# A change to a kernel

A Trainium2 kernel in raw Bass. Each change is traced through the code before it is run; then its result is given, and at the end why.

## The inputs

From the reference program:

~~~python
kernel_name = 'mk_perceiver_d4_seqx_r4_c803b6'
~~~

The reference program's inputs, by name, type and shape:

~~~text
x: float32 [2, 256, 256]
ctx_1024: float32 [2, 4096, 256]
L0_xattn_Wk: float32 [256, 256]
L0_xattn_Wv: float32 [256, 256]
L0_xattn_bv: float32 [256]
L0_xattn_Wq: float32 [256, 256]
L0_xattn_bq: float32 [256]
L0_xattn_Wo: float32 [256, 256]
L0_xattn_bo: float32 [256]
L0_attn_Wq: float32 [256, 256]
L0_attn_bq: float32 [256]
L0_attn_Wk: float32 [256, 256]
L0_attn_bk: float32 [256]
L0_attn_Wv: float32 [256, 256]
L0_attn_bv: float32 [256]
L0_attn_dist_emb: float32 [1023, 16]
L0_ffn_w_router: float32 [256, 8]
L0_ffn_w_up: float32 [7, 256, 1024]
L0_ffn_w_gate: float32 [7, 256, 1024]
L0_ffn_w_down: float32 [7, 1024, 256]
L0_ffn_ws_up: float32 [256, 1024]
L0_ffn_ws_gate: float32 [256, 1024]
L0_ffn_ws_down: float32 [1024, 256]
L1_xattn_ln_m_g: float32 [256]
L1_xattn_ln_m_b: float32 [256]
L1_xattn_ln_l_g: float32 [256]
L1_xattn_ln_l_b: float32 [256]
L1_xattn_Wq: float32 [256, 1024]
L1_xattn_Wkv: float32 [256, 2048]
L1_xattn_Wout: float32 [1024, 256]
L1_attn_Wq: float32 [256, 256]
L1_attn_Wk: float32 [256, 256]
L1_attn_Wv: float32 [256, 256]
L1_attn_Wo: float32 [256, 256]
L1_attn_Wbet: float32 [256, 16]
L1_attn_Wf: float32 [256, 16]
L1_attn_norm_w: float32 [256]
L1_ffn_Wg: float32 [256, 8]
L1_ffn_bg: float32 [8]
L1_ffn_W1: float32 [8, 256, 1024]
L1_ffn_b1: float32 [8, 1024]
L1_ffn_W2: float32 [8, 1024, 256]
L1_ffn_b2: float32 [8, 256]
L2_xattn_Wq: float32 [256, 256]
L2_xattn_bq: float32 [256]
L2_xattn_Wk: float32 [256, 256]
L2_xattn_bk: float32 [256]
L2_xattn_Wv: float32 [256, 256]
L2_xattn_bv: float32 [256]
L2_xattn_Wo: float32 [256, 256]
L2_xattn_bo: float32 [256]
L2_attn_ln1_g: float32 [256]
L2_attn_ln1_b: float32 [256]
L2_attn_Wqkv: float32 [256, 768]
L2_attn_bqkv: float32 [768]
L2_attn_Wo: float32 [256, 256]
L2_attn_bo: float32 [256]
L2_attn_ln2_g: float32 [256]
L2_attn_ln2_b: float32 [256]
L2_attn_W1: float32 [256, 1024]
L2_attn_b1: float32 [1024]
L2_attn_W2: float32 [1024, 256]
L2_attn_b2: float32 [256]
L2_ffn_expert_embeddings: float32 [8, 256]
L2_ffn_first_linear: float32 [8, 512, 256]
L2_ffn_second_linear: float32 [8, 256, 512]
L3_xattn_Wq: float32 [256, 256]
L3_xattn_bq: float32 [256]
L3_xattn_Wk: float32 [256, 256]
L3_xattn_bk: float32 [256]
L3_xattn_Wv: float32 [256, 256]
L3_xattn_bv: float32 [256]
L3_xattn_Wo: float32 [256, 256]
L3_xattn_bo: float32 [256]
L3_attn_W_in: float32 [1024, 256]
L3_attn_conv_w: float32 [512, 4]
L3_attn_conv_b: float32 [512]
L3_attn_W_x: float32 [96, 512]
L3_attn_W_dt: float32 [512, 64]
L3_attn_b_dt: float32 [512]
L3_attn_A_log: float32 [512, 16]
L3_attn_D_param: float32 [512]
L3_attn_W_out: float32 [256, 512]
L3_ffn_gate_w: float32 [16, 256]
L3_ffn_ws_in: float32 [256, 256]
L3_ffn_vs_in: float32 [256, 256]
L3_ffn_ws_out: float32 [256, 256]
L3_ffn_e_win: float32 [16, 256, 128]
L3_ffn_e_vin: float32 [16, 256, 128]
L3_ffn_e_wout: float32 [16, 128, 256]
~~~

## The kernel

This version passes the check below. Parts that the changes do not touch are left out, as marked.

~~~python
import itertools
from contextlib import ExitStack, contextmanager
import numpy as np
import concourse.bass as bass
from concourse import mybir
ALU = mybir.AluOpType
ACT = mybir.ActivationFunctionType
F32 = mybir.dt.float32
BF16 = mybir.dt.bfloat16
U32 = mybir.dt.uint32
AX = mybir.AxisListType.X
P = 128
B = 2
S = 256
D = 256
KC = D // P
T = B * S
TT = T // P
QT = S // P
CTX = 4096
NH = 16
# ... lines 22 to 31 left out
def stage(nc, *names, repeated=False):
# ... lines 33 to 35 left out
    with ExitStack() as held:
        sems = [held.enter_context(nc.semaphore(n, num=row[i])) for i, n in enumerate(names)]
        with nc.Block(no_gpsimd_drain=True) as block:
            yield (block, *sems)
# ... lines 40 to 50 left out
class Tensors:
# ... lines 52 to 57 left out
    def sb(self, name, shape, dt=F32):
        return self.held.enter_context(self.nc.sbuf_tensor(name, shape, dt))
    def sem(self, name):
        return self.held.enter_context(self.nc.semaphore(name, num=next(NUMBERS["now"].lasting)))
    def ps(self, name, shape, dt=F32):
        return self.held.enter_context(self.nc.psum_tensor(name, shape, dt))
# ... lines 64 to 202 left out
def project_residual(nc, k, srcT, w, name, chunks=KC, bias=None, held=None):
    with Tensors(nc) as t, stage(nc, name + "_load", name + "_mm", name + "_sum") as (block, load, mm, summed):
# ... lines 205 to 223 left out
        def _(dve):
            if bias is not None:
                dve.wait_ge(here, loads)
                for i in range(TT):
                    last = nc.vector.tensor_tensor(k.X[:, i, :], k.X[:, i, :], br[:, :], ALU.add)
# ... lines 229 to 233 left out
def context_attention_one_head(nc, k, d):
    KT = CTX // P
    STEPS = KT // 2
    NB = CTX // 512
    NP = QT * NB
# ... lines 239 to 241 left out
    with Tensors(nc) as t:
# ... lines 243 to 256 left out
        with Tensors(nc) as u:
# ... lines 258 to 262 left out
            bv = u.sb("l0_bv", [P, KC])
# ... lines 264 to 271 left out
            def fetch_more(sp):
# ... lines 273 to 276 left out
                sp.dma_start(bv[:, :], d["L0x_bv"]).then_inc(more_load, 16)
# ... lines 278 to 281 left out
            with Tensors(nc) as v, stage(nc, "l0q_mm", "l0q_ev", "l0q_spread", "l0q_vo_mm") as (block, mm, ev, spread, vo_mm):
# ... lines 283 to 323 left out
                def _(dve):
# ... lines 325 to 331 left out
                    for c in range(KC):
                        nc.vector.tensor_copy(bvs[:, c, :], bv[:, c:c + 1].broadcast_to([P, P])).then_inc(spread, 1)
# ... lines 334 to 336 left out
        with Tensors(nc) as u, stage(nc, *["l0_" + n for n in names]) as (block, *sems):
            (casts, peaks, peak_read, diag, scored, exps, averaged, divided, normed, stat, var, root, rooted, norm, turned, copied,
             stored0, stored1) = sems
            stored = (stored0, stored1)
            pk = u.sb("l0_pk", [P, B, QT, NB])
            mx = u.sb("l0_mx", [P, B, QT])
# ... lines 343 to 350 left out
            psm = u.ps("l0_psm", [P, 2, 512])
            pss = u.ps("l0_pss", [P, 2, 2, S])
# ... lines 353 to 355 left out
            def _(sp):
# ... lines 357 to 365 left out
                for x in range(4):
# ... lines 367 to 369 left out
                    sp.wait_ge(averaged, STEPS // 4 * (x + 1))
# ... lines 371 to 378 left out
            def _(pool):
                pool.wait_ge(peaks, NP)
# ... lines 381 to 384 left out
            def _(pe):
                def peak(b, n):
# ... lines 387 to 391 left out
                    if NP * b + n >= 2:
                        pe.wait_ge(peak_read, NP * b + n - 1)
# ... lines 394 to 397 left out
                def scores(b, s):
# ... lines 399 to 403 left out
                    if a >= 2:
                        pe.wait_ge(exps, a - 1)
# ... lines 406 to 413 left out
                    m.then_inc(scored, 1)
                def average(a):
                    b, s = divmod(a, STEPS)
                    pe.wait_ge(exps, a + 1)
# ... lines 418 to 426 left out
                    m.then_inc(averaged, 1)
                def turn(b, q):
# ... lines 429 to 450 left out
            def _(dve):
                def read(b, n):
                    dve.wait_ge(peaks, NP * b + n + 1)
                    nc.vector.reduce_max(pk[:, b, n % QT, n // QT:n // QT + 1], psm[:, n % 2, :], AX).then_inc(peak_read, 1)
                def diagonal(b):
                    dve.wait_ge(peak_read, NP * (b + 1))
                    nc.vector.reduce_max(mx[:, b, :], pk[:, b, :, :], AX).then_inc(normed, 1)
# ... lines 458 to 483 left out
                def divide(b):
                    dve.wait_ge(averaged, STEPS * (b + 1))
# ... lines 486 to 507 left out
            def _(act):
# ... lines 509 to 516 left out
                for a in range(B * STEPS):
                    b, s = divmod(a, STEPS)
                    act.wait_ge(scored, a + 1)
                    if a >= 2:
                        act.wait_ge(averaged, a - 1)
                    nc.scalar.activation(pr[:, a % 2, :, :], pss[:, a % 2, :, :], ACT.Exp, scale=SCALE).then_inc(exps, 1)
# ... lines 523 to 592 left out
class NarrowContext:
# ... lines 594 to 597 left out
    SEMS = "c_here0 c_here1 c_here2 c_here3 mm read1 read2 read3 v_mm v_ev part1 part2 out0 out1 out2 v_out0 v_out1 v_out2".split()
# ... lines 599 to 604 left out
        for pre in self.LAYERS:
# ... lines 606 to 614 left out
        for l, pre in enumerate(self.LAYERS):
            sp.dma_start(self.bias[:, l, :], self.d[pre + "_b2"][0][:, 1, :]).then_inc(self.w_here[l], 16)
            sp.dma_start(self.w[:, l, :, :, :], self.d[pre + "_w3"][0][:, 1:3]).then_inc(self.w_here[l], 16)
def context_share(nc, k, d, cx, first, last, sems):
    (c_here0, c_here1, c_here2, c_here3, mm, read1, read2, read3, v_mm, v_ev, part1, part2, out0, out1, out2, v_out0, v_out1, v_out2) = sems
    c_here, outs, v_outs = (c_here0, c_here1, c_here2, c_here3), (out0, out1, out2), (v_out0, v_out1, v_out2)
    CRING, SRING, CHUNK, PER = cx.CRING, cx.SRING, cx.CHUNK, cx.PER
    mine = cx.PIECES[first:last]
    N = len(mine)
# ... lines 624 to 626 left out
    class Share:
        turns = TILES + 2
        @staticmethod
        def load(sp, q):
            b, l, j = mine[q]
            if q >= CRING:
                sp.wait_ge(mm, KC * (q - CRING + 1))
                if with_values(q - CRING + 1):
                    sp.wait_ge(v_mm, PER // 2 * with_values(q - CRING + 1))
# ... lines 636 to 641 left out
        def transfers(sp):
            for q in range(N):
# ... lines 644 to 648 left out
                if b == 1:
                    y = with_values(q)
                    sp.wait_ge(v_ev, PER // 2 * (y + 1))
# ... lines 652 to 663 left out
        def products(pe, weights=()):
            def keys(n):
                q, m = divmod(n, KC)
                l = mine[q][1]
                if weights and m == 0 and (q == 0 or l != mine[q - 1][1]):
                    pe.wait_ge(weights[l], 32)
                if m == 0:
                    pe.wait_ge(c_here[q % CRING], 16 * (q // CRING + 1))
                if n >= 4:
                    pe.wait_ge(read3, n - 3)
                for c in range(KC):
                    i = nc.tensor.matmul(cx.psk[:, n % 4, :], cx.w[:, l, 0, c, m * P:(m + 1) * P], cx.cT[:, q % CRING, c, :],
                                         start=(c == 0), stop=(c == KC - 1), skip_group_check=True)
                i.then_inc(mm, 1)
            def values(n):
                q, r = divmod(n, PER // 2)
                l = mine[q][1]
                y = PER // 2 * with_values(q) + r
                if y >= 2:
                    pe.wait_ge(v_ev, y - 1)
                for h in range(2):
                    kt = 2 * r + h
                    for c in range(KC):
                        i = nc.tensor.matmul(cx.psv[:, y % 2, h * D:(h + 1) * D], cx.cT[:, q % CRING, c, kt * P:(kt + 1) * P], cx.w[:, l, 1, c, :],
                                             start=(c == 0), stop=(c == KC - 1))
                i.then_inc(v_mm, 1)
            def subtract(n, part):
                q, m = divmod(n, KC)
                pe.wait_ge((read1, read2)[part], n + 1)
                nc.tensor.matmul(cx.psk[:, n % 4, :], k.less[:, :], cx.kst[:, q % SRING, m, part, :], start=False, stop=True,
                                 skip_group_check=True).then_inc((part1, part2)[part], 1)
            for n in range(TILES + 2):
                if n < TILES:
                    keys(n)
                    if mine[n // KC][0] == 1:
                        values(n)
                if 1 <= n <= TILES:
                    subtract(n - 1, 0)
                if n >= 2:
                    subtract(n - 2, 1)
        @staticmethod
        def reads(act, n):
# ... lines 706 to 710 left out
            if n < TILES:
# ... lines 712 to 715 left out
                if mine[q][0] == 1:
                    y = with_values(q)
                    act.wait_ge(v_mm, PER // 2 * y + r + 1)
                    if r == 0 and y >= SRING:
                        act.wait_ge(v_outs[y % SRING], 16 * (y // SRING))
                    nc.scalar.copy(cx.vst[:, y % SRING, 2 * r:2 * r + 2, :, 0:HD16],
                                   cx.psv[:, (PER // 2 * y + r) % 2, :].rearrange("p (t h e) -> p t h e", t=2, h=NH)).then_inc(v_ev, 1)
# ... lines 723 to 727 left out
def narrow_attention(nc, k, d, pre, KPd, Vd, OT):
    hd, UH, NU, VW, RING = HD16, 4, 4, HD16 + 1, 4
    STEPS = CTX // P
    SCALE = float(hd) ** -0.5
    UNITS = B * NU
    NJ = CTX // 512
    NP = UH * QT * NJ
    SLOTS, AHEAD, LATE = 32, 12, 4
    ROW_SLOT = 28
    CHUNK, CRING, SRING = 512, 4, 3
    NCH, PER = CTX // CHUNK, CHUNK // P
    NV = STEPS // 2
    KPART = (0, 1, 0, 1, 0, 2)
# ... lines 741 to 750 stand in the diff
        bias = u.sb(pre + "_b", [P, KC])
        wv = u.sb(pre + "_wv", [P, KC, D])
        cT = u.sb(pre + "_vcT", [P, CRING, KC, CHUNK])
        vst = u.sb(pre + "_vvst", [P, SRING, PER, NH, VW])
        pick_in = u.sb(pre + "_pick_in", [P, 4, P])
        pick = u.sb(pre + "_pick", [P, 4, P], BF16)
        bv = u.sb(pre + "_bv", [P, NU])
        sel = u.sb(pre + "_sel", [P, P])
        qp = u.sb(pre + "_qp", [P, 3, KC, T], BF16)
        QM = u.sb(pre + "_QM", [P, NU, 2, T], BF16)
        QS = u.sb(pre + "_QS", [P, NH, T], BF16)
        KH = u.sb(pre + "_KH", [P, 2, CTX], BF16)
        KS = u.sb(pre + "_KS", [P, 2, UH, CTX], BF16)
        V = u.sb(pre + "_V", [P, 2, STEPS, UH * VW])
        pk = u.sb(pre + "_pk", [P, 2, UH * QT, NJ])
        mx = u.sb(pre + "_mx", [P, 2, UH * QT], BF16)
        pr = u.sb(pre + "_pr", [P, RING, UH, S])
        rec = pick_in[:, :, :].rearrange("p (n x) q -> p n (x q)", n=2)
        pss = u.ps(pre + "_pss", [P, 4, 512])
        psm = u.ps(pre + "_psm", [P, 3, 512])
        pso = u.ps(pre + "_pso", [P, 512])
        def where(n):
# ... lines 773 to 778 stand in the diff
            return (m, i, i + NP // SLOTS) if m < UNITS else (m, 0, 0)
        @block.sync
        def _(sp):
            def stack(n, which=range(3)):
                b, c, half = where(n)
                of_half = KPd[b, c][:, 64 * half:64 * half + 64, :].rearrange("x (r h) n -> r x (h n)", h=UH)
                into = KS[:, n % 2, :, :].rearrange("p h n -> p (h n)")
                for x in which:
                    parts = (of_half[:, 0:2], of_half[:, 0:2], of_half[:, 0:3:2])[x]
                    sp.dma_start(into[2 * hd * x:2 * hd * (x + 1)], parts).then_inc(ks_in[n % 2], 16)
            def values(n):
                b, x = divmod(n, NU)
                sp.dma_start(V[:, n % 2, :, :], Vd[b][:, :, x * UH * VW:(x + 1) * UH * VW]).then_inc(v_in[n % 2], 16)
            def leading(n):
                b, c, half = where(n)
                for x in range(2):
                    sp.dma_start(KH[64 * x:64 * x + 64, n % 2, :], KPd[b, c][0][64 * half:64 * half + 64]).then_inc(kh_in[n % 2], 16)
            def context(j):
                if j >= CRING:
                    sp.wait_ge(v_mm, PER // 2 * (j - CRING + 1))
                sp.dma_start(cT[:, j % CRING, :, :], d["ctxT"][0][:, :, j * CHUNK:(j + 1) * CHUNK]).then_inc(c_here[j % CRING], 16)
            sp.dma_start(w[:, :, :], d[pre + "_w3"][0][:, 0]).then_inc(w_here, 16)
            sp.dma_start(bias[:, :], d[pre + "_b2"][0][:, 0, :]).then_inc(w_here, 16)
            sp.dma_start(pick_in[:, :, :], d["peak_pick"]).then_inc(w_here, 16)
# ... lines 803 to 815 stand in the diff
            for j in range(NCH):
                if j + CRING < NCH:
                    context(j + CRING)
                sp.wait_ge(v_ev, PER // 2 * (j + 1))
                sp.dma_start(Vd[0][:, j * PER:(j + 1) * PER, :],
                             vst[:, j % SRING, :, :, :].rearrange("p t h e -> p t (h e)")).then_inc(v_outs[j % SRING], 16)
                if NCH - CRING <= j < NCH - 1:
                    stack(0, [j - NCH + CRING])
# ... lines 824 to 828 left out
            for n in range(UNITS - 2):
                sp.wait_ge(peak, n + 1)
                leading(n + 2)
                sp.wait_ge(scored, STEPS * (n + 1))
                stack(n + 2)
                sp.wait_ge(averaged, STEPS * (n + 1))
                values(n + 2)
        @block.gpsimd
        def _(pool):
            nc.gpsimd.memset(vst[:, :, :, :, hd:VW], 1.0).then_inc(ones_in, 1)
            pool.wait_ge(ones_in, 1)
            pool.wait_ge(sel_in, 1)
            nc.gpsimd.memset(KS[ONE:ONE + 1, 0, :, :], 1.0).then_inc(ones_rows, 1)
            pool.wait_ge(ones_rows, 1)
            nc.gpsimd.memset(KS[ONE:ONE + 1, 1, :, :], 1.0).then_inc(ones_rows, 1)
        @block.tensor
        def _(pe):
            taken = [0]
            rows_out = {}
            def claim():
                x = taken[0]
                taken[0] += 1
# ... lines 851 to 863 stand in the diff
                    j, qt, h = peak_of(i)
                    for r, x in enumerate((claim(), claim())):
                        nc.tensor.matmul(psm[:, x % 3, :], QM[64 * r:64 * r + 64, y, h, b * S + qt * P:b * S + (qt + 1) * P],
                                         KH[64 * r:64 * r + 64, n % 2, j * 512:(j + 1) * 512], start=True, stop=True).then_inc(turn, 1)
            def picked(i):
                y, h = divmod(i, 2)
                if i >= 4 and i % 2:
                    pe.wait_ge(masked_more, (i - 3) // 2)
                elif i >= 4:
                    pe.wait_ge(masked, i // 2 + 1)
                elif i >= 2:
                    pe.wait_ge(masked, i - 1)
                nc.tensor.matmul(pss[:, 2 + i % 2, :], pick[:, 2 * (y % 2) + h, :], qp[:, 0, y // 2, :], start=True, stop=True).then_inc(sel_mm, 1)
            def rows(n):
                pe.wait_ge(peak, n + 1)
                for e in range(2):
                    x = claim()
                    for h in range(2):
                        for qt in range(QT):
                            hq = (2 * e + h) * QT + qt
                            i = nc.tensor.matmul(psm[ONE:ONE + 1, x % 3, h * S + qt * P:h * S + (qt + 1) * P], mx[:, n % 2, hq:hq + 1],
                                                 k.less[:, :], start=True, stop=True)
                    i.then_inc(turn, 1)
                rows_out[n] = taken[0]
            def denominators(n):
                x = claim()
                b, y = divmod(n, NU)
                pe.wait_ge(o_copied, n + 1)
                nc.tensor.matmul(psm[:, x % 3, 0:S], sel[:, :], OT[:, y, b * S:(b + 1) * S], start=True, stop=True).then_inc(turn, 1)
            def scores(n, s):
                b = n // NU
                a = n * STEPS + s
                if s == 0:
                    pe.wait_ge(turn_read, rows_out[n])
                    pe.wait_ge(ks_in[n % 2], 16 * 3 * (n // 2 + 1))
                    if n < 2:
                        pe.wait_ge(ones_rows, n + 1)
                if a >= 2:
                    pe.wait_ge(exps, a - 1)
                for h in range(UH):
                    i = nc.tensor.matmul(pss[:, 2 * (a % 2) + h // 2, h % 2 * S:(h % 2 + 1) * S], KS[0:ONE + 1, n % 2, h, s * P:(s + 1) * P],
                                         QS[0:ONE + 1, n % NU * UH + h, b * S:(b + 1) * S], start=True, stop=True)
                i.then_inc(scored, 1)
            def average(n, s):
                a = n * STEPS + s
                pe.wait_ge(exps, a + 1)
                if s == 0:
                    pe.wait_ge(v_in[n % 2], 16 * (n // 2 + 1))
                    if n >= 1:
                        pe.wait_ge(o_copied, n)
# ... lines 914 to 916 left out
                i.then_inc(averaged, 1)
            def first_values(n, h):
                j, r = divmod(n, PER // 2)
                if h == 0:
                    if r == 0:
                        pe.wait_ge(c_here[j % CRING], 16 * (j // CRING + 1))
                    if n >= 2:
                        pe.wait_ge(v_ev, n - 1)
                for c in range(KC):
                    kt = 2 * r + h
                    i = nc.tensor.matmul(pss[:, 2 + n % 2, h * D:(h + 1) * D], cT[:, j % CRING, c, kt * P:(kt + 1) * P], wv[:, c, :],
                                         start=(c == 0), stop=(c == KC - 1))
                if h == 1:
                    i.then_inc(v_mm, 1)
            keep_busy(nc, k, psm[:, 2, 0:P], 14)
            pe.wait_ge(w_here, 48)
            for m in range(KC):
                for c in range(KC):
                    i = nc.tensor.matmul(pss[:, m, :], w[:, c, m * P:(m + 1) * P], k.NT[:, c, :], start=(c == 0), stop=(c == KC - 1),
                                         skip_group_check=True)
                i.then_inc(q_mm, 1)
            for part in range(2):
                for m in range(KC):
                    pe.wait_ge(q_act, KC * part + m + 1)
                    nc.tensor.matmul(pss[:, m, :], k.less[:, :], qp[:, part, m, :], start=False, stop=True,
                                     skip_group_check=True).then_inc((part1, part2)[part], 1)
            pe.wait_ge(sel_in, 1)
# ... lines 944 to 950 stand in the diff
                    pe.wait_ge(masked, NU + 1)
# ... lines 952 to 958 stand in the diff
            products(1, LATE, AHEAD)
            pe.wait_ge(cleared, 1)
            pe.wait_ge(qs_in, 16 * len(QPART))
            pe.wait_ge(v_ev, NV)
            for n in range(UNITS):
                for x in range(SLOTS):
                    if x % 2 == 0:
# ... lines 966 to 971 left out
                    products(*of_slot(n, x))
# ... lines 973 to 975 left out
                    elif x == 0 and n >= 1:
# ... lines 977 to 981 left out
            keep_busy(nc, k, pss[:, 0, 0:P], 10)
        @block.scalar
        def _(act):
            act.wait_ge(w_here, 48)
            for part in range(3):
                for m in range(KC):
                    act.wait_ge((q_mm, part1, part2)[part], m + 1)
                    nc.scalar.activation(qp[:, part, m, :], pss[:, m, :], ACT.Identity, bias=bias[:, m:m + 1]).then_inc(q_act, 1)
            for i in range(3, 2 * NU, 2):
                act.wait_ge(sel_mm, i + 1)
                nc.scalar.copy(QM[:, i // 2, 1, :], pss[:, 3, :]).then_inc(masked_more, 1)
            act.wait_ge(ones_in, 1)
            for n in range(NV):
                j, r = divmod(n, PER // 2)
                act.wait_ge(v_mm, n + 1)
                if r == 0 and j >= SRING:
                    act.wait_ge(v_outs[j % SRING], 16 * (j // SRING))
                nc.scalar.copy(vst[:, j % SRING, 2 * r:2 * r + 2, :, 0:hd],
                               pss[:, 2 + n % 2, :].rearrange("p (t h e) -> p t h e", t=2, h=NH)).then_inc(v_ev, 1)
            for a in range(UNITS * STEPS):
                act.wait_ge(scored, a + 1)
                if a >= RING:
                    act.wait_ge(averaged, a - RING + 1)
                nc.scalar.activation(pr[:, a % RING, :, :].rearrange("p h q -> p (h q)"),
                                     pss[:, 2 * (a % 2):2 * (a % 2) + 2, :].rearrange("p x q -> p (x q)"), ACT.Exp, scale=SCALE).then_inc(exps, 1)
        @block.vector
        def _(dve):
            links, taken = [0], [0]
            def link(i):
                links[0] += 1
                i.then_inc(chain, 1)
                dve.wait_ge(chain, links[0])
            def written():
                x = taken[0]
                taken[0] += 1
                dve.wait_ge(turn, x + 1)
                return x
            def read_peaks(n, first, last):
                for i in range(first, last):
                    j, qt, h = peak_of(i)
                    x = written()
                    nc.vector.reduce_max(pk[:, n % 2, h * QT + qt, j:j + 1], psm[:, x % 3, :], AX).then_inc(turn_read, 1)
# ... lines 1024 to 1029 stand in the diff
                    x = written()
                    if n == 0:
                        dve.wait_ge(qs_in, 16 * len(QPART))
                    nc.vector.tensor_copy(QS[ONE:ONE + 1, h0 + 2 * e:h0 + 2 * e + 2, b * S:(b + 1) * S],
                                          psm[ONE:ONE + 1, x % 3, :].rearrange("p (h q) -> p h q", h=2)).then_inc(turn_read, 1)
            def copy_out(n):
                b, y = divmod(n, NU)
                dve.wait_ge(averaged, STEPS * (n + 1))
                nc.vector.tensor_copy(OT[:, y, b * S:(b + 1) * S], pso[:, 0:S]).then_inc(o_copied, 1)
            def normalize(n):
                b, y = divmod(n, NU)
                part = OT[:, y, b * S:(b + 1) * S]
                x = written()
                nc.vector.reciprocal(rec[:, n % 2, :], psm[:, x % 3, 0:S]).then_inc(turn_read, 1)
                dve.wait_ge(turn_read, x + 1)
                link(nc.vector.tensor_tensor(rec[:, n % 2, :], part, rec[:, n % 2, :], ALU.mult))
                nc.vector.tensor_scalar(part, rec[:, n % 2, :], bv[:, y:y + 1], None, ALU.add)
            nc.vector.memset(pso[:, :], 0.0).then_inc(cleared, 1)
            dve.wait_ge(w_here, 48)
            nc.vector.tensor_copy(pick[:, :, :], pick_in[:, :, :]).then_inc(sel_in, 1)
            for x in range(2):
                dve.wait_ge(sel_mm, x + 1)
                nc.vector.tensor_copy(QM[:, 0, x, :], pss[:, 2 + x, :]).then_inc(masked, 1)
# ... lines 1053 to 1059 stand in the diff
            for n in range(UNITS):
                for x in range(SLOTS):
                    if x == 1 and n >= 1:
                        copy_out(n - 1)
                    if n == UNITS - 1 and x % 4 == 2 and x // 4 < UNITS - 1:
                        normalize(x // 4)
                    if x == ROW_SLOT and n + 1 < UNITS:
                        take_rows(n + 1)
                    read_peaks(*of_slot(n, x))
# ... lines 1069 to 1078 left out
def cross_layouts(a, i, rows, cols, spread):
# ... lines 1080 to 1084 left out
    a["sum_rows"] = np.ascontiguousarray((r[:, None] // 32 == r // 32) & (r[:, None] % 32 == HD16), dtype=np.float32)
# ... lines 1086 to 1088 left out
    def by_head(v):
        wide = np.zeros((NH, 32, v.shape[-1]), np.float32)
        wide[:, 0:HD16] = v.reshape(NH, HD16, -1)
        return wide.reshape(NH * 32, -1)
    for n, pre in (("L2_xattn_", "L2x"), ("L3_xattn_", "L3x")):
        a[pre + "_w3"] = np.stack([rows(i[n + w].T[:, order]) for w, order in (("Wq", mixed), ("Wk", mixed), ("Wv", np.arange(D)))], 1)[None]
        a[pre + "_b2"] = np.stack([cols(i[n + w][mixed]) for w in ("bq", "bk")], 1)[None]
        a[pre + "_bvT"] = cols(by_head(i[n + "bv"][:, None]))
        a[pre + "_wo4"], a[pre + "_bo"] = rows(by_head(i[n + "Wo"].T)), spread(i[n + "bo"])
def latent_attention(nc, k, d, pre, OT):
    hd, KEYS, GROUPS, RING = HD64, CTX + S, 4, 4
    KT = KEYS // P
# ... lines 1101 to 1103 left out
    NK, NV = KC * NB, KT // 2
    TILES = NK + NV
    STEPS = KT // 2
# ... lines 1107 to 1109 left out
    names = ("c_load0 c_load1 c_load2 c_load3 latents nt_here wq_load wk_load wv_load q_mm q_ev tile_mm tile_ev k_cast peaks peak_read peak rows row_in "
             "scored exps averaged sum_dve sum_pool den o_done chain").split()
    with Tensors(nc) as t:
# ... lines 1113 to 1122 left out
        with nc.Fori(0, B) as b:
            with Tensors(nc) as u, stage(nc, *[pre + "_" + n for n in names], repeated=True) as (block, *sems):
                (c_load0, c_load1, c_load2, c_load3, latents, nt_here, wq_load, wk_load, wv_load, q_mm, q_ev, tile_mm, tile_ev, k_cast, peaks, peak_read, peak, rows, row_in,
                 scored, exps, averaged, sum_dve, sum_pool, den, o_done, chain) = sems
# ... lines 1127 to 1131 left out
                pk = u.sb(pre + "_pk", [P, KC, QT, 2, NB])
                mx = u.sb(pre + "_mx", [P, KC, 4])
# ... lines 1134 to 1136 left out
                pss = u.ps(pre + "_pss", [P, 4, 512])
                psm = u.ps(pre + "_psm", [P, 2, 512])
                pso = u.ps(pre + "_pso", [P, 512])
                pst = u.ps(pre + "_pst", [P, 512])
                def averages_of(n):
                    return pso[:, 0:S] if n == 0 else psm[:, 1, 0:S]
# ... lines 1143 to 1146 left out
                def peak_banks(qt):
                    return psm[:, :, :] if qt == 0 else pss[:, 2:4, :]
# ... lines 1149 to 1164 left out
                def _(pool):
                    nc.gpsimd.tensor_copy(nt[:, :, :], k.NT[:, :, bass.ds(b * S, S)]).then_inc(nt_here, 1)
                    nc.gpsimd.tensor_copy(cT[:, :, CTX:KEYS], k.NT[:, :, bass.ds(b * S, S)]).then_inc(latents, 1)
                    for g in range(GROUPS):
# ... lines 1169 to 1173 left out
                        for a in range(ALL):
                            n, s = divmod(a, STEPS)
                            A, U = ALL * g + a, KC * g + n
                            pool.wait_ge(exps, A + 1)
# ... lines 1178 to 1186 left out
                def _(pe):
                    def queries(g):
# ... lines 1189 to 1193 left out
                        for m in range(KC):
                            for c in range(KC):
                                i = nc.tensor.matmul(psm[:, 0, m * S:(m + 1) * S], w[:, 0, c, m * P:(m + 1) * P], nt[:, c, :],
                                                     start=(c == 0), stop=(c == KC - 1))
                        i.then_inc(q_mm, 1)
                    def peak_products(g, first, last):
                        for i in range(first, last):
                            m, j = divmod(i, NB)
                            o, w_ = NQ[j]
                            if i == 0:
                                pe.wait_ge(q_ev, QEV * (g + 1))
                                if g >= 1:
                                    pe.wait_ge(o_done, KC * g)
                                    pe.wait_ge(exps, ALL * g)
# ... lines 1208 to 1216 left out
                    def tile(g, n):
# ... lines 1218 to 1221 left out
                        elif g >= 1:
                            pe.wait_ge(exps, ALL * g - 1)
# ... lines 1224 to 1229 left out
                        for c in range(2):
                            if n < NK:
                                m, j = divmod(n, NB)
                                o, w_ = NQ[j]
                                i = nc.tensor.matmul(pss[:, x, 0:w_], w[:, 1, c, m * P:(m + 1) * P], cT[:, c, o:o + w_],
                                                     start=(c == 0), stop=(c == KC - 1))
                            else:
                                kt = 2 * (n - NK) + c
                                for e in range(KC):
                                    i = nc.tensor.matmul(pss[:, x, c * D:(c + 1) * D], cT[:, e, kt * P:(kt + 1) * P], w[:, 2, e, :],
# ... lines 1240 to 1243 left out
                    def peak_rows(g, m):
                        U = KC * g + m
                        pe.wait_ge(peak, U + 1)
                        if U >= 1:
                            pe.wait_ge(row_in, 2 * U) if m else pe.wait_ge(o_done, U)
                        for h in range(2):
                            for qt in range(QT):
                                i = nc.tensor.matmul(pst[64 * h:64 * h + 1, qt * P:(qt + 1) * P], mx[:, m, 2 * qt + h:2 * qt + h + 1],
                                                     k.ident[:, :], start=True, stop=True)
                        i.then_inc(rows, 1)
                    def scores(g, a):
# ... lines 1255 to 1261 left out
                        if a >= 2:
                            pe.wait_ge(exps, ALL * g + a - 1)
                        x = 2 * (a % 2)
                        for h in range(2):
                            half = slice(64 * h, 64 * h + 64)
                            nc.tensor.matmul(pss[:, x + h, :], k.onesb[half, :], mrow[half, n, :, :].rearrange("p e q -> p (e q)"),
                                             start=True, stop=False, skip_group_check=True)
                        for e in range(2):
                            kt = 2 * s + e
                            for h in range(2):
                                half = slice(64 * h, 64 * h + 64)
                                i = nc.tensor.matmul(pss[:, x + h, e * S:(e + 1) * S], K[half, n, kt * P:(kt + 1) * P], Q[half, g % 2, n, :],
                                                     start=False, stop=True, skip_group_check=True)
                        i.then_inc(scored, 1)
                    def average(g, a):
                        n, s = divmod(a, STEPS)
                        A, U = ALL * g + a, KC * g + n
                        pe.wait_ge(exps, A + 1)
# ... lines 1280 to 1290 left out
                        i.then_inc(averaged, 1)
# ... lines 1292 to 1335 left out
                def _(act):
# ... lines 1337 to 1346 left out
                    for g in range(GROUPS):
                        for n in range(TILES):
                            evict(g, n)
                        for a in range(ALL):
                            A = ALL * g + a
                            act.wait_ge(scored, A + 1)
                            if A >= RING:
                                act.wait_ge(averaged, A - RING + 1)
# ... lines 1355 to 1357 left out
                            nc.scalar.activation(pr[:, A % RING, :, :, :].rearrange("p h e q -> p (h e q)"),
                                                 pss[:, x:x + 2, :].rearrange("p h n -> p (h n)"), ACT.Exp, scale=SCALE).then_inc(exps, 1)
                @block.vector
                def _(dve):
                    links = [0]
                    def link(i):
                        links[0] += 1
                        i.then_inc(chain, 1)
                        dve.wait_ge(chain, links[0])
                    def take_queries(g):
                        dve.wait_ge(q_mm, g + 1)
                        for m in range(KC):
                            nc.vector.tensor_copy(Q[:, g % 2, m, :], psm[:, 0, m * S:(m + 1) * S]).then_inc(q_ev, 1)
                            nc.vector.tensor_copy(Qb[:, g % 2, m, :], psm[:, 0, m * S:(m + 1) * S]).then_inc(q_ev, 1)
                    def read_peaks(g, first, last):
                        for i in range(first, last):
                            m, j = divmod(i, NB)
                            for qt in range(QT):
                                n = QT * (PEAKS * g + i) + qt + 1
                                dve.wait_ge(peaks, n)
                                nc.vector.reduce_max(pk[:, m, qt, :, j], peak_banks(qt)[:, :, 0:NQ[j][1]], AX).then_inc(peak_read, 1)
                            if j == NB - 1:
                                dve.wait_ge(peak_read, n)
                                link(nc.vector.reduce_max(mx[:, m, :], pk[:, m, :, :, :].rearrange("p t h j -> p (t h) j"), AX))
                                nc.vector.tensor_scalar(mx[:, m, :], mx[:, m, :], -1.0, None, ALU.mult).then_inc(peak, 1)
# ... lines 1383 to 1387 left out
                    def sum_step(g, a):
                        n, s = divmod(a, STEPS)
                        A, U = ALL * g + a, KC * g + n
                        dve.wait_ge(exps, A + 1)
# ... lines 1392 to 1399 left out
                    def normalize(g, n):
                        U = KC * g + n
                        dve.wait_ge(den, U + 1)
                        dve.wait_ge(averaged, STEPS * (U + 1))
# ... lines 1404 to 1437 left out
def experts(nc, k, pieces, name, n_experts, chunks, body, kind, weights, b1=None):
# ... lines 1439 to 1442 left out
    STEPS = body * chunks
    NR = 2
    with nc.Fori(0, n_experts // body) as it, Tensors(nc) as t:
        with stage(nc, *[name + f"_load{i}" for i in range(PIECES)], name + "_w", name + "_in", name + "_act", name + "_hid",
                   name + "_out", name + "_added") as (block, *sems):
            loads, (w_here, in_done, act_done, hid_done, out_done, added) = sems[:PIECES], sems[PIECES:]
# ... lines 1449 to 1541 left out
def route(nc, k, d, name, E, kind, W, capacity=0, pos=None, loaded=None, held=None):
    K2 = kind in ("capacity_slots", "capacity_tokens")
    with Tensors(nc) as t, stage(nc, name + "_load", name + "_mm", name + "_chain", name + "_act", name + "_shifted", name + "_choices") as (
# ... lines 1545 to 1591 left out
        def _(dve):
            links = [0]
            def link(i):
                links[0] += 1
                i.then_inc(chain, 1)
                dve.wait_ge(chain, links[0])
# ... lines 1598 to 1669 left out
def layer0_ff(nc, k, d):
    E, CH, MT, RING = 8, 8, 10, 3
# ... lines 1672 to 1677 left out
    with Tensors(nc) as t:
# ... lines 1679 to 1705 left out
        with stage(nc, *[name + "_" + n for n in names]) as (block, *sems):
            (routed, ranked, chain, shifted, exped, choices, slots, tiles, x_in0, x_in1, turned, turn_ev, t_here0, t_here1, t_here2, s_mm, s_act, s_hid,
             s_down, s_added, t_mm, t_act, t_hid, t_down, y_ev, y_out) = sems
# ... lines 1709 to 1777 left out
            def _(pe):
# ... lines 1779 to 1795 left out
                def turn(j):
# ... lines 1797 to 1876 left out
            def _(dve):
                links = [0]
                def link(i):
                    links[0] += 1
                    i.then_inc(chain, 1)
                    dve.wait_ge(chain, links[0])
# ... lines 1883 to 1958 left out
def layer1_ff(nc, k, d):
    E, CH, CAP = 8, 8, -(-12 * T * 2 // 80)
    CW, TAIL = 160, 32
    RING, PER = 6, CH // 2
    PW = 2 * (KC * P + D)
    GROUPS = ((0, 3), (3, 6), (6, 8))
    KT = E + 2
    name = "f1e"
    with Tensors(nc) as t:
# ... lines 1968 to 1989 left out
        with stage(nc, *[name + "_" + n for n in names]) as (block, *sems):
            (marked, weighted, gath, gath_act, gath_dve, up_mm, gelu, down_mm, tail_mm, y_ev, turned, turn_ev, out_mm) = sems
# ... lines 1992 to 2024 left out
            def _(pe):
# ... lines 2026 to 2053 left out
                def turn(kt):
# ... lines 2055 to 2167 left out
def layer2_ff(nc, k, d):
    E, CH, CAP = 8, 4, T // 8
    PER, PW, KT = CH // 2, 2 * (KC * P + D), E // 2
    name = "f2e"
    with Tensors(nc) as t:
# ... lines 2173 to 2191 left out
        with stage(nc, *[name + "_" + n for n in names]) as (block, *sems):
            (marked, weighted, gath, gath_act, gath_dve, up_mm, hid, down_mm, y_ev, turned, turn_ev, out_mm) = sems
# ... lines 2194 to 2212 left out
            def _(pe):
# ... lines 2214 to 2234 left out
                def turn(kt):
# ... lines 2236 to 2336 left out
def latent_weights(t, d, pre):
# ... lines 2338 to 2340 left out
    held.bv = t.sb(pre + "_bv", [P, D])
    held.loads = q_load, k_load, v_load = [t.sem(pre + "_" + n + "_load") for n in "qkv"]
    def issue(sp):
# ... lines 2344 to 2348 left out
        sp.dma_start(held.bv[:, :], d[pre + "_bv"]).then_inc(v_load, 16)
    held.issue = issue
    return held
def latent_projections(nc, k, d, pre, held, qT, kT, V, fetch=None):
    with Tensors(nc) as t, stage(nc, pre + "qk_mm", pre + "v_mm") as (block, qk_mm, v_mm):
        loads = held.loads
        v_load = loads[2]
        w, bqk, bv = held.w, held.bqk, held.bv
# ... lines 2357 to 2363 left out
        def _(pe):
# ... lines 2365 to 2372 left out
            for i in range(TT):
                for c in range(KC):
                    m = nc.tensor.matmul(psv[:, i, 0:D], k.NT[:, c, i * P:(i + 1) * P], w[:, 2, c, :], start=(c == 0), stop=(c == KC - 1))
                m.then_inc(v_mm, 1)
# ... lines 2377 to 2384 left out
        def _(dve):
            nc.vector.memset(V[:, :, D:D + HD16], 0.0)
            dve.wait_ge(v_load, 32)
            for i in range(TT):
                dve.wait_ge(v_mm, i + 1)
# ... lines 2390 to 2399 left out
def self_attention(nc, k, d, pre, held, qT, kT, V, O, relative):
    hd, HPC, RW = HD16, P // HD16, 3 * P
    N = B * NH
# ... lines 2403 to 2411 left out
    with Tensors(nc) as u:
        names = "masked scaled_keys rel_dve rel_act rel out0 out1 out2 out3 add0 add1 add2 add3 add4 add5 add6 add7 scored summed peak expd turned pT_done av evicted flipped chain scaled added".split()
        with stage(nc, *[pre + "_" + n for n in names]) as (block, *sems):
            (masked, scaled_keys, rel_dve, rel_act, rel, out0, out1, out2, out3, add0, add1, add2, add3, add4, add5, add6, add7, scored, summed, peak, expd, turned,
             pT_done, av, evicted, flipped, chain, scaled, added) = sems
# ... lines 2417 to 2422 left out
            mx = u.sb(pre + "_mx", [P, N, QT])
# ... lines 2424 to 2437 left out
            pss = u.ps(pre + "_pss", [P, 2, QT, S])
# ... lines 2439 to 2481 left out
            def _(pe):
                def turn(n):
# ... lines 2484 to 2510 left out
                def products(p, x):
                    side, i = divmod(x, 2)
                    if x == 0:
                        pe.wait_ge(masked, 4 * (p + 1))
                    if 0 < p < LAG or p == 0 and x:
                        keep_busy(nc, k, pst[:, 0, 0, 0, :], 2)
                    if 4 * p + x >= 1:
                        pe.wait_ge(rel_act, 4 * p + x)
                        pe.wait_ge(rel_dve, 4 * p + x)
                    for r in range(2):
                        part = slice(64 * r, 64 * r + 64)
                        nc.tensor.matmul(psr[:, r, 0:RW], (qz, kz)[side][part, (2 * p + r) % MR, i * P:(i + 1) * P],
                                         emb[part, side, P * (1 - i):P * (1 - i) + RW], start=True, stop=True).then_inc(rel, 1)
# ... lines 2524 to 2801 left out
ROW = 3 * HD16 + C8
def delta_blocks(nc, k, d, heads, gates, packed, own, cx, last):
    NB = GROUP // C8
    NG = S // GROUP
    with Tensors(nc) as t, stage(nc, "b_load", "b_zero", "b_chain", "b_prod", "b_used", "b_done", "b_out", *["bn_" + n for n in cx.SEMS]) as (
# ... lines 2807 to 2814 left out
        X = t.sb("b_X", [P, NB, C8, 2 * HD16])
# ... lines 2816 to 2818 left out
        pk = t.sb("b_packed", [P, NB, C8 + 1, ROW])
# ... lines 2820 to 3490 left out
~~~

## The check

Each version is built for the chip and then run in the instruction-level simulator with its race detector on. The run must end, and the outputs must be finite and agree with the reference within bounds. A version can fail by a data race, a semaphore race, a deadlock, NaN or inf, wrong values, a read of memory that it has not written, or a refusal by the build. The simulator fills memory that was never written with NaN and refuses most reads of bytes that still belong to an earlier tile.

## Change 1, to the kernel above

~~~diff
--- before.py
+++ after.py
@@ -741,10 +741,10 @@
     QPART = (0, 0, 1, 1, 2, 0)
     ONE = len(KPART) * hd
     names = ("w_here wv_here q_mm q_act part1 part2 sel_mm sel_in masked masked_more scratch_out qs_in kh_in0 kh_in1 ks_in0 ks_in1 v_in0 v_in1 cleared ones_rows ones_in "
-             "c_here0 c_here1 c_here2 c_here3 v_mm v_ev v_out0 v_out1 v_out2 turn turn_read peak scored exps averaged o_copied chain").split()
+             "c_here0 c_here1 c_here2 c_here3 v_mm v_ev v_out0 v_out1 v_out2 turn turn_read wide wide_read peak scored exps averaged o_copied chain").split()
     with Tensors(nc) as u, stage(nc, *[pre + "_" + n for n in names]) as (block, *sems):
         (w_here, wv_here, q_mm, q_act, part1, part2, sel_mm, sel_in, masked, masked_more, scratch_out, qs_in, kh_in0, kh_in1, ks_in0, ks_in1, v_in0, v_in1, cleared,
-         ones_rows, ones_in, c_here0, c_here1, c_here2, c_here3, v_mm, v_ev, v_out0, v_out1, v_out2, turn, turn_read, peak, scored, exps, averaged, o_copied, chain) = sems
+         ones_rows, ones_in, c_here0, c_here1, c_here2, c_here3, v_mm, v_ev, v_out0, v_out1, v_out2, turn, turn_read, wide, wide_read, peak, scored, exps, averaged, o_copied, chain) = sems
         kh_in, ks_in, v_in, c_here, v_outs = (kh_in0, kh_in1), (ks_in0, ks_in1), (v_in0, v_in1), (c_here0, c_here1, c_here2, c_here3), (v_out0, v_out1, v_out2)
         qscratch = nc.dram_tensor(pre + "_query_parts", (3, KC, P, T), BF16, kind="Internal").ap()
         w = u.sb(pre + "_w", [P, KC, D])
@@ -773,6 +773,8 @@
             return n // NU, n % NU // 2, n % 2
         def peak_of(i):
             return i // (2 * 2 * QT), i // 4 % QT, i // 2 % 2 + 2 * (i % 2)
+        def wide_banks(x):
+            return psm[:, 0:2, :] if x % 2 == 0 else pss[:, 0:2, :]
         def of_slot(n, x):
             i = AHEAD + x * NP // SLOTS
             m, i = (n + 1, i) if i < NP else (n + 2, i - NP)
@@ -803,13 +805,13 @@
             leading(0)
             leading(1)
             sp.dma_start(wv[:, :, :], d[pre + "_w3"][0][:, 2]).then_inc(wv_here, 16)
+            sp.dma_start(bv[:, :], d[pre + "_bvT"]).then_inc(wv_here, 16)
+            sp.dma_start(sel[:, :], d["sum_rows"]).then_inc(wv_here, 16)
             for j in range(CRING):
                 context(j)
             sp.wait_ge(q_act, 3 * KC)
             for c in range(KC):
                 sp.dma_start(qscratch[:, c].rearrange("x p s -> p x s"), qp[:, :, c, :]).then_inc(scratch_out, 16)
-            sp.dma_start(bv[:, :], d[pre + "_bvT"]).then_inc(wv_here, 16)
-            sp.dma_start(sel[:, :], d["sum_rows"]).then_inc(wv_here, 16)
             sp.wait_ge(scratch_out, 16 * KC)
             for s, part in enumerate(QPART):
                 sp.dma_start(QS[s // 2 * 2 * hd + s % 2:(s // 2 + 1) * 2 * hd:2, :, :].rearrange("p (x h) s -> p x h s", h=UH), qscratch[part].rearrange("c (x r h) s -> r (c x) h s", r=hd, h=UH)).then_inc(qs_in, 16)
@@ -851,13 +853,26 @@
                 if x >= 3:
                     pe.wait_ge(turn_read, x - 2)
                 return x
+            def first_products(x):
+                if x == 0:
+                    pe.wait_ge(kh_in[0], 32)
+                    pe.wait_ge(masked, 2)
+                if x == 1:
+                    pe.wait_ge(q_act, 3 * KC)
+                if x >= 2:
+                    pe.wait_ge(wide_read, x - 1)
+                j, qt, h = peak_of(2 * x)
+                for r in range(2):
+                    i = nc.tensor.matmul(wide_banks(x)[:, r, :], QM[64 * r:64 * r + 64, 0, h, qt * P:(qt + 1) * P],
+                                         KH[64 * r:64 * r + 64, 0, j * 512:(j + 1) * 512], start=True, stop=True)
+                i.then_inc(wide, 1)
             def products(n, first, last):
                 b, y = divmod(n, NU)
                 if first == 0 and last:
                     pe.wait_ge(kh_in[n % 2], 32 * (n // 2 + 1))
-                    if n == 0:
-                        pe.wait_ge(masked, 2)
-                    elif n < NU:
+                    if n == 1:
+                        pe.wait_ge(wide_read, NP // 2)
+                    if n < NU:
                         pe.wait_ge(masked, n + 2)
                         pe.wait_ge(masked_more, n)
                 for i in range(first, last, 2):
@@ -944,7 +959,8 @@
             for i in range(2):
                 picked(i)
             for n in range(NV):
-                products(0, n * NP // NV, (2 * n + 1) * NP // NV // 2)
+                first_products(2 * n)
+                first_products(2 * n + 1)
                 if n == 0:
                     for i in range(2, 2 * NU):
                         picked(i)
@@ -952,7 +968,6 @@
                     pe.wait_ge(masked_more, NU - 1)
                     pe.wait_ge(wv_here, 48)
                 first_values(n, 0)
-                products(0, (2 * n + 1) * NP // NV // 2, (n + 1) * NP // NV)
                 first_values(n, 1)
             products(1, 0, LATE)
             rows(0)
@@ -1024,6 +1039,13 @@
                     if i == NP - 1:
                         dve.wait_ge(turn_read, x + 1)
                         nc.vector.reduce_max(mx[:, n % 2, :], pk[:, n % 2, :, :], AX).then_inc(peak, 1)
+            def read_first_peaks(x):
+                j, qt, h = peak_of(2 * x)
+                dve.wait_ge(wide, x + 1)
+                nc.vector.reduce_max(pk[:, 0, h * QT + qt::2 * QT, j], wide_banks(x), AX).then_inc(wide_read, 1)
+                if x == NP // 2 - 1:
+                    dve.wait_ge(wide_read, NP // 2)
+                    nc.vector.reduce_max(mx[:, 0, :], pk[:, 0, :, :], AX).then_inc(peak, 1)
             def take_rows(n):
                 b, h0 = n // NU, n % NU * UH
                 for e in range(2):
@@ -1053,7 +1075,8 @@
             for i in range(2, 2 * NU, 2):
                 dve.wait_ge(sel_mm, i + 1)
                 nc.vector.tensor_copy(QM[:, i // 2, 0, :], pss[:, 2, :]).then_inc(masked, 1)
-            read_peaks(0, 0, NP)
+            for x in range(NP // 2):
+                read_first_peaks(x)
             read_peaks(1, 0, LATE)
             take_rows(0)
             read_peaks(1, LATE, AHEAD)
~~~

### Trace

**Step 1, the hunks in order.**
1. `names` and the unpacking gain `wide wide_read` after `turn_read`, in both lists.
2. `wide_banks(x)`: even x gives `psm[:, 0:2, :]`, odd x gives `pss[:, 0:2, :]`.
3. On sync, the loads of `bv` and `sel` (`wv_here`) move before the `context` loads.
4. On tensor, `first_products(x)` is new; `products` loses its n == 0 branch and gains a `wide_read` wait for n == 1.
5. The value loop calls `first_products(2 * n)` and `(2 * n + 1)`.
6. The second `products(0, ...)` in that loop goes.
7. On vector, `read_first_peaks(x)` is new, writing `pk[:, 0]` and `mx[:, 0]`.
8. `read_peaks(0, 0, NP)` becomes a loop over NP // 2.

**Step 2, semaphores.** The new list has 40 names, against 38 before, with the same order on both sides. `stage` takes `row[i]`; the length of the row is in left-out lines, so a limit between 38 and 40 cannot be tested. The Trainium skill's 256 semaphores per NeuronCore do not settle how the rows are cut. This stays a small open risk.

**Step 3, moved loads.** `wv_here` still gets 16 from `wv`, `bv` and `sel`, 48 in all, and the wait shown is `pe.wait_ge(wv_here, 48)`, the full count. The destinations are separate tensors of this stage, and an earlier load has no earlier reader to disturb. The first four `context` calls have j < CRING and do not wait, so sync still reaches `sp.wait_ge(q_act, 3 * KC)`. Nothing is lost.

**Step 4, coverage.** UH=4, QT=2, NJ=8, so NP=64; NV=16, and the calls run x=0..31. `peak_of(2x)` gives j=x//4, qt=x//2%2, h=x%2.
- x=0: j 0, qt 0, h 0.
- x=13: j 3, qt 0, h 1.
- x=31: j 7, qt 1, h 1.

Row half r=0 of `QM` is head h and r=1 is head h+2, which agrees with the second term `2 * (i % 2)` of `peak_of`. With n=0, b and y are 0, so `QM[..., 0, h, qt * P:...]` and `KH[..., 0, ...]` are the operands the old call used.

**Step 5, the reduce output.** `pk[:, 0, h * QT + qt::2 * QT, j]` has step 4 over 8. For h=1, qt=1 it names 3 and 7, that is (1,1) and (h=3: 3*2+1=7). Shape [P,2] matches a [P,2,512] input reduced over X. Does an integer last index suit an output? `latent_attention` writes `pk[:, m, qt, :, j]` from a two-bank input in the same way. Each bank lands in the head of its r. All eight columns and eight j are written before `mx` is reduced, behind `dve.wait_ge(wide_read, NP // 2)`, i.e. 32. No unwritten `pk` is read.

**Step 6, operands and first waits.** x=0 waits `kh_in[0]` for 32, which is both DMAs of `leading(0)`; `leading(2)` cannot add before `peak` reaches 1. `masked` at 2 covers `QM[:, 0, 0]` and `QM[:, 0, 1]`, both DVE copies in that order. These replace the removed n == 0 waits.

**Step 7, banks.** Can x=1 overwrite `pss` 0:2 while ScalarE still reads the query projection? All six such reads increment `q_act`, and x=1 waits for 6. From x=2, `wide_read >= x - 1` means read x-2 has completed: x=2 waits 1 (read 0), x=31 waits 30 (read 29). So PE writes one pair while DVE reads the other. `picked` and `first_values` use `pss` 2 and 3, other banks. `keep_busy` before the loop uses `psm` 2.

The two row tiles r=0 and r=1 write different banks, so the row-tile collision does not arise. Only r=1 increments `wide`; the Trainium skill's TensorE page states that matmuls start and complete in program order, so one increment on the last covers both.

**Step 8, leaving the wide phase.** `claim` starts at 0, and x=0,1,2 have no wait. `products(1, 0, LATE)` first waits `wide_read` for 32, so `psm` 0 and 1 are read out; bank 2 held only `keep_busy` output. Scores for a=0 write `pss` 0 and 1 later on the same PE queue, after that same wait. `of_slot` yields n+1 or n+2, or an empty range, so `products` never needs an n=0 case, and units from NU on skip the mask waits as before.

**Step 9, the counters.** PE claims: products(1,0,4) takes 0..3, rows(0) takes 4,5, then products(1,4,12) takes 6..13. DVE: read_peaks(1,0,4), take_rows(0), read_peaks(1,4,12), the same numbers. `rows_out[0]` is 6, which DVE supplies. Waits on `turn_read` use the shared numbering with no constant 64 in the printed lines. `peak` rises once in `read_first_peaks(31)`, so `rows(0)` and `leading(2)` get their 1, after every product on `KH[:, 0]` has been read.

**Step 10, a cycle?** At n=0 PE issues x=0 and x=1 with no `wide_read` wait, then `picked(2..7)`. DVE copies `QM` at i=2,4,6 before its first wide read, and those need only `picked`; ScalarE copies 3,5,7 likewise. `masked` reaches 5 and `masked_more` 3, so PE continues. x=2 then needs read 0, which DVE is free to do. At the end, reads 30 and 31 need only `wide`, already issued, so the wait for 32 ends. The `first_values` waits on `v_ev` do not depend on DVE. No cycle.

**Step 11, later reuse.** `pk[:, 0]` and `mx[:, 0]` are next written for unit 2. By then DVE has taken the rows of unit 0, whose `turn` increments follow PE's reads of `mx[:, 0]`. The order of the `mx` reduce before later `pk` writes on DVE is that of the replaced code.

**Step 12, weighing.** No fault was found. The riskiest new access is the odd wide write into `pss` 0:2, borrowed between projection and scores; `pe.wait_ge(q_act, 3 * KC)` closes its start and `pe.wait_ge(wide_read, NP // 2)` its end. What remains is the unseen semaphore row length. The forecast is that the version passes.

Verdict before the run: it passes the check (chance of passing: 88 in 100).

### Result

The version passed the check. It also gave the right result on a Trainium2 chip.

## Why change 1 passed

A near version failed with a data race:

~~~text
PsumBankConflict: PSUM bank conflict (core 0): PE WRITE(L2x_pss) and the earlier Activation READ(L2x_pss) both use PSUM bank 0, partitions 0-31, and nothing orders them: the earlier instruction is Activation instruction #1225 and engine PE is only synchronized with Activation instructions through #1224.
Prior Instruction I-18274 : ACT Activation wait:S[L2x_part2]>=1 out=[dt.bfloat16@L2x_qp_set+2048:[[3072, 128], [1, 512]]] in=[dt.float32@L2x_pss_set:[[2048, 128], [1, 512]], dt.float32@L2x_b_set:[[2, 128], [1, 1]], 1, 0] func=ActivationFunctionType.Identity  update:S[L2x_q_act]++1
[cut]
~~~

From that version to this one:

~~~diff
--- before.py
+++ after.py
@@ -858,4 +858,6 @@
                     pe.wait_ge(kh_in[0], 32)
                     pe.wait_ge(masked, 2)
+                if x == 1:
+                    pe.wait_ge(q_act, 3 * KC)
                 if x >= 2:
                     pe.wait_ge(wide_read, x - 1)
~~~

The easiest place to break is the odd turn, which borrows banks that ScalarE has just been reading. `wide_banks(1)` is `pss[:, 0:2, :]`, and ScalarE reads `pss[:, m, :]` three times per m for the query projection, giving six `q_act` increments. PE's earlier waits, `pe.wait_ge(q_act, KC * part + m + 1)` for part 0 and 1, reach only 4. The reads of part 2, increments 5 and 6, follow PE's last subtraction into those banks, and the `masked` wait says nothing about them. `pe.wait_ge(q_act, 3 * KC)` at x == 1 waits for 6 before bank 0 or 1 is written.

The near version lacks exactly that wait. Its message names the pair: a PE write to `L2x_pss` bank 0 and ScalarE instruction #1225, which waits on `L2x_part2` for 1 and writes `L2x_qp` at +2048, so part 2, m = 0. PE was ordered only through #1224, the fourth read. The second bank would likely have the same gap at m = 1.

The deciding rule, that two engines may not meet unordered in one bank and quadrant, comes from the message and from the Trainium skill's PSUM page. Later turns are held by `pe.wait_ge(wide_read, x - 1)`, and the hand-over by `pe.wait_ge(wide_read, NP // 2)`.

The trace in hindsight. The forecast was right. Step 7 decided it: it asked whether x=1 could overwrite banks still being read and closed that with the wait for 6. Step 2 rested on the left-out row of semaphore numbers, and the passing result settles that 40 names fit. Step 5 closed the integer last index of `pk` by a similar line elsewhere; the result settles that the build takes it. Step 11 leaned on the replaced code for the order of the `mx` reduce, and the race detector raised nothing there.

To carry over. When a change lends PSUM banks to a new phase, count the last reads by the banks' former user and check that the writer waits for all of them, not only for those an earlier dependency already covered.
